# A change to a kernel

A Trainium2 kernel in raw Bass. Each change is traced through the code before it is run; then its result is given, and at the end why.

## The inputs

From the reference program:

~~~python
kernel_name = 'mk_gnn_ffn_d2_gnn_r8_5c246f'
~~~

The reference program's inputs, by name, type and shape:

~~~text
x: float32 [6250, 256]
src: int32 [206250]
dst: int32 [206250]
edge_weight: float32 [206250]
L0_gnn_W: float32 [256, 256]
L0_ffn_router_w1: float32 [256, 128]
L0_ffn_router_b1: float32 [128]
L0_ffn_router_w2: float32 [128, 6]
L0_ffn_router_b2: float32 [6]
L0_ffn_expert_w1: float32 [6, 256, 256]
L0_ffn_expert_b1: float32 [6, 256]
L0_ffn_expert_w2: float32 [6, 256, 256]
L0_ffn_expert_b2: float32 [6, 256]
L0_ffn_expert_w3: float32 [6, 256, 256]
L0_ffn_expert_b3: float32 [6, 256]
L1_gnn_W: float32 [2, 128, 256]
L1_gnn_b: float32 [2, 128]
L1_gnn_a: float32 [2, 256]
L1_ffn_gate_w: float32 [256, 16]
L1_ffn_gate_b: float32 [16]
L1_ffn_w1: float32 [16, 256, 512]
L1_ffn_b1: float32 [16, 512]
L1_ffn_w2: float32 [16, 512, 256]
L1_ffn_b2: float32 [16, 256]
L1_ffn_gamma: float32 [256]
L1_ffn_beta: float32 [256]
~~~

## The kernel

This version passes the check below. Parts that the changes do not touch are left out, as marked.

~~~python
from contextlib import ExitStack, contextmanager
import concourse.bass as bass
from concourse import mybir
ALU = mybir.AluOpType
ACT = mybir.ActivationFunctionType
AX = mybir.AxisListType
F32 = mybir.dt.float32
BF16 = mybir.dt.bfloat16
I32 = mybir.dt.int32
P = 128
EPS = 1e-5
SLOPE = 0.2
N, D, EDGES = 6250, 256, 206250
# ... lines 14 to 18 left out
CHUNK = 26
NCHUNK = LANE // CHUNK
BUCKETS = NT + 1
assert NCHUNK * CHUNK == LANE and NCHUNK % 2 == 0
GROUP = 256
GB = GROUP // P
RING = 8
# ... lines 26 to 31 left out
HD = D // 2
HW = HD + 1
# ... lines 34 to 64 left out
    def sem(name):
        own.append(nc.alloc_semaphore(name=name))
        return own[-1]
# ... lines 68 to 74 left out
def widen(ap, n):
    return ap.unsqueeze(2).to_broadcast([ap.shape[0], ap.shape[1], n])
def sort_and_project(nc, sem, bank, c, a, dram):
    with ExitStack() as ctx, stage(nc, sem) as (sem, pool_sem):
        sb = lambda n, s, d: ctx.enter_context(nc.sbuf_tensor(n, s, d))
        X, ident, tri, ones, iota = c["X"], c["ident"], c["tri"], c["ones"], c["iota"]
# ... lines 81 to 93 left out
        member = sb("member", [P, BUCKETS, CHUNK], F32)
        ranks = sb("ranks", [P, BUCKETS, CHUNK], F32)
        own = sb("own", [P, BUCKETS, CHUNK], F32)
        first_col = sb("first_col", [P, BUCKETS], F32)
        run = sb("run", [P, BUCKETS], F32)
# ... lines 99 to 153 left out
        psC = bank[1]
# ... lines 155 to 158 left out
        with nc.Block() as block:
            @block.sync
            def _(sp):
# ... lines 162 to 171 left out
                sp.dma_start(X[:, 0:NT - 1, :], a["x"][0:full, :].rearrange(
                    "(t p) d -> p t d", p=P)).then_inc(x_in, 16)
                sp.dma_start(X[0:LAST, NT - 1, :], a["x"][full:N, :]).then_inc(x_in, 16)
# ... lines 175 to 225 left out
            def _(dve):
                steps = Count()
                def link(ins):
                    ins.then_inc(dve_done, 1)
                    dve.wait_ge(dve_done, steps.next())
# ... lines 231 to 233 left out
                nc.vector.memset(X[:, NT - 1, :], 0.0).then_inc(pads_set, 1)
# ... lines 235 to 243 left out
                for b in range(BUCKETS):
                    link(nc.vector.tensor_scalar(hits[:, :], tile_h[:, :], float(b), None, ALU.is_equal,
# ... lines 246 to 250 left out
                link(nc.vector.tensor_scalar(groups_i[:, 0, :], psC[:, BUCKETS:2 * BUCKETS], float(GROUP - 1), None,
# ... lines 252 to 256 left out
                link(nc.vector.tensor_tensor_scan(group_end[:, :], ones[:, 0:BUCKETS], groups[:, :], 0.0,
                                                  ALU.mult, ALU.add))
                link(nc.vector.tensor_tensor(group_start[:, :], group_end[:, :], groups[:, :], ALU.subtract))
                link(nc.vector.memset(group_start[:, NT:NT + 1], float(NGROUP)))
                link(nc.vector.scalar_tensor_tensor(run[:, :], group_start[:, :], float(GROUP), psC[:, 0:BUCKETS],
                                                    ALU.mult, ALU.add))
                link(nc.vector.tensor_tensor(past[:, :, :], spread(group_end[:, 0:NT], NQ),
                                             widen(group_no[:, :], NT), ALU.is_le))
                link(nc.vector.tensor_reduce(tid_f[:, :], past[:, :, :], AX.X, ALU.add))
                nc.vector.tensor_scalar(tid_i[:, :], tid_f[:, :], float(NT - 1), None, ALU.min).then_inc(tid_ready, 1)
                def rank(t0, s, wait_slot):
                    link(nc.vector.tensor_tensor(member[:, :, :], bucket_iota[:, :, :],
                                                 spread(tile_f[:, bass.ds(t0, CHUNK)], BUCKETS), ALU.is_equal))
                    link(nc.vector.tensor_copy(first_col[:, :], member[:, :, 0]))
                    link(nc.vector.tensor_tensor(member[:, :, 0], member[:, :, 0], run[:, :], ALU.add))
                    link(nc.vector.tensor_tensor_scan(ranks[:, :, :].rearrange("p b t -> p (b t)"),
                                                      carry_mask[:, :, :].rearrange("p b t -> p (b t)"),
                                                      member[:, :, :].rearrange("p b t -> p (b t)"), 0.0,
                                                      ALU.mult, ALU.add))
                    link(nc.vector.tensor_copy(member[:, :, 0], first_col[:, :]))
                    nc.vector.tensor_copy(run[:, :], ranks[:, :, CHUNK - 1])
                    link(nc.vector.tensor_tensor(own[:, :, :], member[:, :, :], ranks[:, :, :], ALU.mult))
                    link(nc.vector.tensor_reduce(pos_f[:, :], own[:, :, :].rearrange("p b t -> p t b"), AX.X,
# ... lines 280 to 286 left out
                def step(i, first):
                    steps.enter(i, 2 * RANK_LINKS + 2 * 3 + 2, 0 if first else 1)
                    for s in range(2):
# ... lines 290 to 293 left out
                        link(nc.vector.bn_stats(stats[:, s, :], X[:, i * 2 + s, :]))
# ... lines 295 to 302 left out
                        nc.vector.tensor_scalar(xn[:, s, :], X[:, i * 2 + s, :], moments[:, s, 0:1],
                                                rstd[:, s:s + 1], ALU.subtract, ALU.mult).then_inc(xn_ready, 1)
# ... lines 305 to 310 left out
                link(nc.vector.bn_stats(stats[:, 0, :], X[:, t, :]))
# ... lines 312 to 317 left out
                nc.vector.tensor_scalar(xn[:, 0, :], X[:, t, :], moments[:, 0, 0:1],
                                        rstd[:, 0:1], ALU.subtract, ALU.mult).then_inc(xn_ready, 1)
# ... lines 320 to 352 left out
            def _(pe):
# ... lines 354 to 361 left out
                nc.tensor.matmul(psC[:, 0:BUCKETS], tri[:, :], lane_count[:, :], start=True, stop=True)
                nc.tensor.matmul(psC[:, BUCKETS:2 * BUCKETS], ones[:, :], lane_count[:, :], start=True,
# ... lines 364 to 385 left out
def gather_sum0(nc, sem, bank, c, dram):
    with ExitStack() as ctx, stage(nc, sem) as (sem, pool_sem):
        sb = lambda n, s, d: ctx.enter_context(nc.sbuf_tensor(n, s, d))
        X, iota, tid = c["X"], c["iota"], c["tid"]
        rec = sb("b_rec", [P, RING, GB, REC], I32)
        rec_f = rec[:, :, :, :].bitcast(F32)
        rows = sb("b_rows", [P, RING, GB, D], F32)
# ... lines 393 to 397 left out
        added = sem("b_added")
        turn = sem("b_turn")
        LAG = 4
        with nc.Block() as block:
# ... lines 402 to 411 left out
            def _(pool):
                def gather(i, k, first):
                    pool.wait_ge(rec_in[k], i * 16 + 16)
                    pool.sem_inc(turn, 1)
                    for e in range(GB):
                        nc.gpsimd.indirect_dma_start(
                            rows[:, k, e, :], None, dram["table0"][:, :],
# ... lines 419 to 421 left out
            def _(dve):
                def build(i, k):
                    dve.wait_ge(rec_in[k], i * 16 + 16)
                    for e in range(GB):
                        last = nc.vector.tensor_scalar(spot[:, k, e, :], iota[:, :], rec_f[:, k, e, 0:1],
                                                       rec_f[:, k, e, 1:2], ALU.is_equal, ALU.mult)
                    last.then_inc(spot_ready, 1)
                def add(i, k, very_first=False):
                    dve.wait_ge(summed, i * RING + (k + 1))
                    if not very_first:
                        dve.wait_ge(added, i * RING + k)
                    dve.sem_inc(turn, 1)
                    t = dve.value_load(tid[0:1, bass.ds(i * RING + k, 1)], min_val=0, max_val=NT - 1)
                    nc.vector.tensor_tensor(X[:, bass.ds(t, 1), :].rearrange("p a d -> p (a d)"),
                                            X[:, bass.ds(t, 1), :].rearrange("p a d -> p (a d)"),
                                            bank[k % RING][:, 0:D], ALU.add).then_inc(added, 1)
# ... lines 438 to 445 left out
            def _(pe):
                def total(i, k, first):
                    pe.wait_ge(spot_ready, i * RING + (k + 1))
                    if not first:
                        pe.wait_ge(added, i * RING + (k + 1 - RING))
                    pe.wait_ge(rows_in[k], (i + 1) * (16 * GB))
                    for e in range(GB):
                        last = nc.tensor.matmul(bank[k][:, 0:D], spot[:, k, e, :], rows[:, k, e, :],
# ... lines 454 to 469 left out
LOT = 7
NLOT = NT // LOT
assert NLOT * LOT == NT
# ... lines 473 to 478 left out
def each_tile(engine, jobs):
# ... lines 480 to 488 left out
    with engine.Fori(peel, NLOT) as i:
        lot(i)
    for s in range(longest):
        for job, lag in jobs:
            if s < lag:
                job(NLOT, s - lag)
def norm_all(nc, dve, link, steps, turn, X, stats, moments, mr, var_ready, dev_ready):
    with dve.Fori(0, NLOT) as i:
        steps.enter(i, 3)
        for s in range(LOT):
            last = nc.vector.bn_stats(stats[:, s, :], X[:, i * LOT + s, :])
# ... lines 500 to 507 left out
    steps.leave(NLOT)
# ... lines 509 to 511 left out
def route(nc, sem, bank, c, a, dram, layer, m):
    E = m["E"]
    L = layer
    hidden = "router_w1" in m
    with ExitStack() as ctx, stage(nc, sem) as (sem, pool_sem):
        sb = lambda n, s, d: ctx.enter_context(nc.sbuf_tensor(f"r{L}_{n}", s, d))
        X, ident, tri, ones = c["X"], c["ident"], c["tri"], c["ones"]
# ... lines 519 to 534 left out
        member = sb("member", [P, E, 2 * NT], F32)
        ranks = sb("ranks", [P, E, 2 * NT], F32)
        carry_mask = sb("carry_mask", [P, E, 2 * NT], F32)
        run = sb("run", [P, 6, E], F32)
# ... lines 539 to 569 left out
        psC = bank[7]
        NW = 4 if hidden else 2
        H_LAG, LOGIT_LAG = 1, (3 if hidden else 2)
        with nc.Block() as block:
            @block.sync
            def _(sp):
# ... lines 576 to 584 left out
                with sp.Fori(0, NLOT) as i:
# ... lines 586 to 593 left out
                for s in range(LOT):
                    sp.wait_ge(xn_out[s], 16 * NLOT)
# ... lines 596 to 602 left out
            def _(dve):
                steps = Count()
                def link(ins):
                    ins.then_inc(dve_done, 1)
                    dve.wait_ge(dve_done, steps.next())
                norm_all(nc, dve, link, steps, turn, X, stats, moments, mr, var_ready, dev_ready)
                def norm(i, s):
# ... lines 610 to 612 left out
                    nc.vector.tensor_scalar(xn[:, s, :], X[:, i * LOT + s, :], mr[:, bass.ds(i * LOT + s, 1), 0],
                                            mr[:, bass.ds(i * LOT + s, 1), 1], ALU.subtract,
                                            ALU.mult).then_inc(xn_ready, 1)
                def logit(i, s):
                    dve.wait_ge(l_summed, i * LOT + (s + 1))
                    dve.sem_inc(turn, 1)
                    nc.vector.tensor_tensor(logits[:, bass.ds(i * LOT + s, 1), :].rearrange("p a e -> p (a e)"),
                                            psL[s % LOT % RH], b2[:, :], ALU.add).then_inc(l_ready, 1)
                dve.wait_ge(w_in, 16 * NW)
                each_tile(dve, [(norm, 0), (logit, LOGIT_LAG + 1)])
                dve.wait_ge(l_ready, NT)
                dve.wait_ge(consts_set, 2)
                v = logits
                if m["softmax"]:
                    link(nc.vector.tensor_reduce(top[:, 0, :], logits[:, :, :], AX.X, ALU.max))
                    nc.vector.tensor_tensor(tmp[:, :, :], logits[:, :, :], widen(top[:, 0, :], E),
                                            ALU.subtract).then_inc(exp_asked, 1)
                    dve.wait_ge(exp_ready, 1)
                    link(nc.vector.tensor_reduce(top[:, 0, :], tmp[:, :, :], AX.X, ALU.add))
                    link(nc.vector.reciprocal(top[:, 1, :], top[:, 0, :]))
                    link(nc.vector.tensor_tensor(logits[:, :, :], tmp[:, :, :], widen(top[:, 1, :], E), ALU.mult))
                for k in range(2):
                    link(nc.vector.tensor_reduce(top[:, k, :], v[:, :, :], AX.X, ALU.max))
                    link(nc.vector.tensor_tensor(tmp[:, :, :], v[:, :, :], widen(top[:, k, :], E), ALU.is_equal))
                    link(nc.vector.tensor_tensor(tmp[:, :, :], tmp[:, :, :], eno[:, :, :], ALU.mult))
                    link(nc.vector.tensor_reduce(top[:, 2, :], tmp[:, :, :], AX.X, ALU.min))
                    link(nc.vector.tensor_tensor(hot[k][:, :, :], eno[:, :, :], widen(top[:, 2, :], E), ALU.is_equal))
                    if k == 0:
                        link(nc.vector.scalar_tensor_tensor(v[:, :, :], hot[0][:, :, :], -3.0e38, v[:, :, :],
                                                            ALU.mult, ALU.add))
                nc.vector.tensor_tensor(top[:, 2, :], top[:, 1, :], top[:, 0, :], ALU.subtract).then_inc(exp_asked, 1)
                dve.wait_ge(exp_ready, 2 if m["softmax"] else 1)
                link(nc.vector.tensor_scalar(top[:, 3, :], top[:, 2, :], 1.0, None, ALU.add))
                link(nc.vector.reciprocal(gates[:, 0, :], top[:, 3, :]))
                link(nc.vector.tensor_tensor(gates[:, 1, :], gates[:, 0, :], top[:, 2, :], ALU.mult))
                link(nc.vector.tensor_tensor(tmp[:, :, :], hot[0][:, :, :], widen(gates[:, 0, :], E), ALU.mult))
                link(nc.vector.tensor_tensor(gates_by[:, :, :], hot[1][:, :, :], widen(gates[:, 1, :], E), ALU.mult))
                link(nc.vector.tensor_tensor(gates_by[:, :, :], gates_by[:, :, :], tmp[:, :, :], ALU.add))
                for k in range(2):
                    link(nc.vector.tensor_copy(member[:, :, k * NT:(k + 1) * NT],
                                               hot[k][:, :, :].rearrange("p t e -> p e t")))
                link(nc.vector.tensor_reduce(run[:, 0, :], member[:, :, :], AX.X, ALU.add))
                dve.sem_inc(counted, 1)
                link(nc.vector.memset(carry_mask[:, :, :], 1.0))
                link(nc.vector.memset(carry_mask[:, :, 0], 0.0))
                dve.wait_ge(summed, 1)
                link(nc.vector.tensor_scalar(blocks_i[:, 0, :], psC[:, E:2 * E], float(P - 1), None, ALU.add))
                link(nc.vector.tensor_scalar(blocks_i[:, 1, :], blocks_i[:, 0, :], 7, None, ALU.arith_shift_right))
                link(nc.vector.tensor_copy(run[:, 1, :], blocks_i[:, 1, :]))
                link(nc.vector.tensor_tensor_scan(run[:, 2, :], ones[:, 0:E], run[:, 1, :], 0.0, ALU.mult, ALU.add))
                link(nc.vector.tensor_tensor(run[:, 3, :], run[:, 2, :], run[:, 1, :], ALU.subtract))
                link(nc.vector.scalar_tensor_tensor(run[:, 4, :], run[:, 3, :], float(P), psC[:, 0:E], ALU.mult, ALU.add))
                link(nc.vector.tensor_scalar(past[:, :], run[:, 2, :], block_no[:, :], None, ALU.is_le))
                link(nc.vector.tensor_reduce(eid_f[:, :], past[:, :], AX.X, ALU.add))
                nc.vector.tensor_scalar(eid_i[:, :], eid_f[:, :], float(E - 1), None, ALU.min).then_inc(eid_ready, 1)
                link(nc.vector.tensor_copy(run[:, 5, :], member[:, :, 0]))
                link(nc.vector.tensor_tensor(member[:, :, 0], member[:, :, 0], run[:, 4, :], ALU.add))
                link(nc.vector.tensor_tensor_scan(ranks[:, :, :].rearrange("p e t -> p (e t)"),
                                                  carry_mask[:, :, :].rearrange("p e t -> p (e t)"),
                                                  member[:, :, :].rearrange("p e t -> p (e t)"), 0.0,
                                                  ALU.mult, ALU.add))
                link(nc.vector.tensor_copy(member[:, :, 0], run[:, 5, :]))
                link(nc.vector.tensor_tensor(member[:, :, :], member[:, :, :], ranks[:, :, :], ALU.mult))
                link(nc.vector.tensor_reduce(ranks[:, 0, :], member[:, :, :].rearrange("p e t -> p t e"), AX.X, ALU.add))
                link(nc.vector.memset(pos[:, :, :], 0))
                link(nc.vector.tensor_scalar(pos[:, :, 0:NT], ranks[:, 0, :].rearrange("p (k t) -> p k t", k=2), -1.0,
                                             None, ALU.add))
            @block.scalar
            def _(act):
                act.dma_start(m["W0"][:, :, :, :], a[m["w"][0]].rearrange("e (k p) f -> p e k f", p=P)
                              ).then_inc(W0_in, 16)
                act.wait_ge(var_ready, 1)
                nc.scalar.activation(mr[:, :, 1], mr[:, :, 1], ACT.Sqrt).then_inc(dev_ready, 1)
                if hidden:
                    act.wait_ge(w_in, 16 * NW)
                def turned(i, s):
                    act.wait_ge(x_turned, i * LOT + (s + 1))
                    after(act, h_summed if hidden else l_summed, i * LOT + (s + 1 - LOT))
                    nc.scalar.activation(xT[:, s, :, :], psT[s % RT], ACT.Copy).then_inc(xT_ready, 1)
                def relu(i, s):
                    q = s % LOT
                    act.wait_ge(h_summed, i * LOT + (s + 1))
                    after(act, l_summed, i * LOT + (s + 1 - LOT))
                    nc.scalar.activation(rh[:, q, :], psH[q % RH], ACT.Relu, bias=b1[:, 0:1]).then_inc(rh_ready, 1)
                each_tile(act, [(turned, 0)] + [(relu, H_LAG)] * hidden)
                for n in range(2 if m["softmax"] else 1):
                    act.wait_ge(exp_asked, n + 1)
                    t = tmp[:, :, :] if n == 0 and m["softmax"] else top[:, 2, :]
                    nc.scalar.activation(t, t, ACT.Exp).then_inc(exp_ready, 1)
                act.wait_ge(W0_in, 16)
            @block.tensor
            def _(pe):
                pe.wait_ge(w_in, 16 * NW)
                def bank_free(sm, i, s, ring):
                    after(pe, sm, i * LOT + (s + 1 - s % LOT + before(s % LOT, ring)))
                def turn_x(i, s):
                    pe.wait_ge(xn_ready, i * LOT + (s + 1))
                    bank_free(xT_ready, i, s, RT)
                    for k in range(KD):
                        last = nc.tensor.transpose(psT[s % RT][:, k, :], xn[:, s, k * P:(k + 1) * P], ident[:, :])
                    last.then_inc(x_turned, 1)
                def sum_h(i, s):
                    q = s % LOT
                    pe.wait_ge(xT_ready, i * LOT + (s + 1))
                    bank_free(rh_ready, i, s, RH)
                    for k in range(KD):
                        last = nc.tensor.matmul(psH[q % RH], w1[:, k, :], xT[:, q, k, :], start=(k == 0),
                                                stop=(k == KD - 1))
                    last.then_inc(h_summed, 1)
                def sum_l(i, s):
                    q = s % LOT
# ... lines 724 to 735 left out
                nc.tensor.matmul(psC[:, 0:E], tri[:, :], run[:, 0, :], start=True, stop=True)
                nc.tensor.matmul(psC[:, E:2 * E], ones[:, :], run[:, 0, :], start=True,
                                 stop=True).then_inc(summed, 1)
def experts(nc, sem, bank, c, a, dram, layer, m):
    E, widths = m["E"], m["widths"]
    NL = len(widths) - 1
# ... lines 742 to 744 left out
    with ExitStack() as ctx, stage(nc, sem) as (sem, pool_sem):
# ... lines 746 to 774 left out
        psB = [psZ[n] for n in range(NL - 1)]
# ... lines 776 to 781 left out
        assert len(WPARTS) < NLOT
        with nc.Block() as block:
            @block.sync
            def _(sp):
                for n in range(NL - 1):
                    sp.dma_start(brow[n][:, :], a[m["b"][n]].rearrange("e (k p) -> (e k) p", p=P)).then_inc(b_in, 16)
                with sp.Fori(0, NLOT) as i:
# ... lines 789 to 810 left out
            def _(pool):
                with pool.Fori(0, NLOT) as i:
# ... lines 813 to 819 left out
                for s in range(LOT):
                    pool.wait_ge(sent[s], 32 * NLOT)
                pool.sem_inc(all_sent, 1)
            @block.vector
            def _(dve):
# ... lines 825 to 832 left out
                peeled(dve, NLOT, places)
# ... lines 834 to 842 left out
            def _(act):
# ... lines 844 to 847 left out
                for n in range(NL - 1):
                    act.wait_ge(b_turned, n + 1)
                    nc.scalar.activation(B[n][:, :, :].rearrange("p e k -> p (e k)"), psB[n][:, 0:NB[n]],
# ... lines 851 to 871 left out
            def _(pe):
                pe.wait_ge(b_in, 16 * (NL - 1))
                for n in range(NL - 1):
                    nc.tensor.transpose(psB[n][:, 0:NB[n]], brow[n][:, :],
# ... lines 876 to 917 left out
def combine(nc, sem, bank, c, a, dram, layer, m, out=None):
    E = m["E"]
    L = layer
    final = out is not None
    with ExitStack() as ctx, stage(nc, sem) as (sem, pool_sem):
        sb = lambda n, s, d: ctx.enter_context(nc.sbuf_tensor(f"c{L}_{n}", s, d))
        X, ident, ones = c["X"], c["ident"], c["ones"]
        gates, gates_by, pos = m["gates"], m["gates_by"], m["pos"]
        pos_ring = sb("pos_ring", [P, LOT, 2], I32)
        yr = sb("yr", [P, LOT, 2, D], F32)
# ... lines 928 to 930 left out
        diag = sb("diag", [P, LOT, 2, P], F32)
# ... lines 932 to 945 left out
        added = sem(f"c{L}_added")
# ... lines 947 to 949 left out
        inv_ready = sem(f"c{L}_inv_ready")
        turn = sem(f"c{L}_turn")
        psG = bank[0]
        psB = [bank[1 + r][:, 0:D] for r in range(2)]
        if final:
# ... lines 955 to 963 left out
        else:
            WIDE = ROW1 + 2
            W = sb("W", [HD, 2, D], F32)
            arow = sb("arow", [4, HD], F32)
            aT = sb("aT", [HD, 4], F32)
            brow = sb("brow", [2, HD], F32)
            bT = sb("bT", [HD, 2], F32)
# ... lines 971 to 997 left out
        NW = 3 if final else 6
        def whole(i, s):
            return X[:, bass.ds(i * LOT + s, 1), :].rearrange("p a d -> p (a d)")
        def normed(i, s):
            return w[:, s % LOT, :] if final else whole(i, s)
        with nc.Block() as block:
            @block.sync
            def _(sp):
                sp.dma_start(bl[:, :], a[m["b_last"]]).then_inc(w_in, 16)
                if final:
# ... lines 1008 to 1010 left out
                    def load(i, s):
                        after(sp, added, i * LOT + (s + 1 - LOT))
                        sp.dma_start(y[:, s, :], tile_rows(dram["xn"], i * LOT + s)).then_inc(xn_in[s], 16)
                    def store(i, s):
                        sp.wait_ge(tile_done, i * LOT + (s + 1))
                        t = i * LOT + s
                        if isinstance(t, int) and t == NT - 1:
                            sp.dma_start(out[t * P:N, :], X[0:LAST, t, :]).then_inc(stored, 16)
# ... lines 1019 to 1022 left out
                else:
# ... lines 1024 to 1027 left out
                    for h in range(2):
                        sp.dma_start(bias[0:1, h * HW:h * HW + HD], a["L1_gnn_b"][h:h + 1, :]).then_inc(w_in, 16)
# ... lines 1030 to 1038 left out
                    for s in range(LOT):
                        sp.wait_ge(row_out[s], 32 * NLOT)
            @block.gpsimd
            def _(pool):
                with pool.Fori(0, NLOT) as i:
                    for s in range(LOT):
                        pool.wait_ge(pos_ready, i * LOT + (s + 1))
                        pool.sem_inc(turn, 1)
                        for k in range(2):
                            nc.gpsimd.indirect_dma_start(
                                yr[:, s, k, :], None, dram["made"][:, :],
                                bass.IndirectOffsetOnAxis(pos_ring[:, s, k:k + 1], 0)).then_inc(rows_in[s], 16)
            @block.vector
            def _(dve):
# ... lines 1053 to 1059 left out
                if not final:
# ... lines 1061 to 1076 left out
                    for h in range(2):
                        dve.wait_ge(w_turned, h + 1)
                        nc.vector.tensor_copy(WX[:, :, h * HW:h * HW + HD], psX[:, 0:D].rearrange(
# ... lines 1080 to 1085 left out
                def add(i, s):
                    q = s % LOT
                    dve.wait_ge(summed, i * LOT + (s + 1))
                    dve.sem_inc(turn, 1)
                    place(i, s + LOT)
                    if final:
                        dve.wait_ge(xn_in[q], (i + s // LOT) * 16 + 16)
                        after(dve, scaled, i * LOT + (s + 1 - LOT))
                    dve.sem_inc(turn, 1)
                    nc.vector.tensor_tensor(normed(i, s), psB[q % 2], y[:, q, :] if final else whole(i, s),
                                            ALU.add).then_inc(added, 1)
                def take_stats(i, s):
                    dve.wait_ge(added, i * LOT + (s + 1))
                    dve.sem_inc(turn, 1)
                    nc.vector.bn_stats(stats[:, s % LOT, :], normed(i, s)).then_inc(stats_ready, 1)
                def aggregate(i, s):
                    dve.wait_ge(stats_ready, i * LOT + (s + 1))
                    dve.sem_inc(turn, 1)
                    nc.vector.bn_aggr(moments[:, s % LOT, :], stats[:, s % LOT, :]).then_inc(var_ready, 1)
                def invert(i, s):
                    q = s % LOT
                    dve.wait_ge(dev_ready, i * LOT + (s + 1))
                    nc.vector.reciprocal(rstd[:, q:q + 1], dev[:, q:q + 1]).then_inc(inv_ready, 1)
                def norm(i, s):
                    q = s % LOT
                    dve.wait_ge(inv_ready, i * LOT + (s + 1))
                    after(dve, x_turned, i * LOT + (s + 1 - LOT))
                    dve.sem_inc(turn, 1)
                    nc.vector.tensor_scalar(xn[:, q, :], whole(i, s), moments[:, q, 0:1], rstd[:, q:q + 1],
                                            ALU.subtract, ALU.mult).then_inc(xn_ready, 1)
                def center(i, s):
                    q = s % LOT
                    nc.vector.scalar_tensor_tensor(w[:, q, :], w[:, q, :], moments[:, q, 0:1], gamma[:, :],
                                                   ALU.subtract, ALU.mult).then_inc(centered, 1)
                def scale(i, s):
                    q = s % LOT
                    dve.wait_ge(inv_ready, i * LOT + (s + 1))
                    dve.wait_ge(centered, i * LOT + (s + 1))
                    dve.sem_inc(turn, 1)
                    nc.vector.scalar_tensor_tensor(whole(i, s), w[:, q, :], rstd[:, q:q + 1], whole(i, s),
                                                   ALU.mult, ALU.add).then_inc(scaled, 1)
                def shift(i, s):
                    dve.wait_ge(scaled, i * LOT + (s + 1))
                    dve.sem_inc(turn, 1)
                    nc.vector.tensor_tensor(whole(i, s), whole(i, s), beta[:, :], ALU.add).then_inc(tile_done, 1)
                def rows(i, s):
                    q = s % LOT
                    dve.wait_ge(projected, i * LOT + (s + 1))
                    after(dve, row_out[q], (i + s // LOT) * 32)
                    nc.vector.tensor_tensor(row[:, q, :], psR[q % 2], bias_rows[:, :], ALU.add).then_inc(row_ready, 1)
                ends = [(shift, 9), (scale, 8), (invert, 7), (center, 7)] if final else [(rows, 13), (norm, 9), (invert, 8)]
                each_tile(dve, ends + [(aggregate, 6), (take_stats, 5), (add, 4)])
            @block.scalar
            def _(act):
                act.wait_ge(eps_set, 1)
                def gates_of(i, s):
                    after(act, turned, i * LOT + (s + 1 - LOT))
                    act.sem_inc(turn, 1)
                    nc.scalar.activation(gs[:, s, :], gates_by[:, bass.ds(i * LOT + s, 1), :].rearrange(
                        "p a e -> p (a e)"), ACT.Copy).then_inc(gs_ready, 1)
                def spread_gates(i, s):
                    after(act, summed, i * LOT + (s + 1 - LOT))
                    act.sem_inc(turn, 1)
                    for k in range(2):
                        last = nc.scalar.activation(diag[:, s % LOT, k, :], ident[:, :], ACT.Copy,
                                                    scale=gates[:, k, bass.ds(i * LOT + s, 1)])
                    last.then_inc(diag_ready, 1)
                def gates_turned(i, s):
                    act.wait_ge(turned, i * LOT + (s + 1))
                    after(act, summed, i * LOT + (s + 1 - LOT))
                    nc.scalar.activation(gT[:, s % LOT, :], psG[0:E, 0:P], ACT.Copy).then_inc(gT_ready, 1)
                def root(i, s):
                    q = s % LOT
                    act.wait_ge(var_ready, i * LOT + (s + 1))
                    after(act, inv_ready, i * LOT + (s + 1 - LOT))
                    nc.scalar.activation(dev[:, q:q + 1], moments[:, q, 1:2], ACT.Sqrt,
                                         bias=eps[:, 0:1]).then_inc(dev_ready, 1)
                def x_copied(i, s):
                    act.wait_ge(x_turned, i * LOT + (s + 1))
                    after(act, projected, i * LOT + (s + 1 - LOT))
                    nc.scalar.activation(xT[:, s % LOT, :, :], psT[s % LOT % 2], ACT.Copy).then_inc(xT_ready, 1)
                def source_scores(i, s):
                    act.wait_ge(s_turned, i * LOT + (s + 1))
                    nc.scalar.activation(ss[:, s % LOT, :], psS, ACT.Copy).then_inc(ss_ready, 1)
                ends = [(root, 6)] if final else [(source_scores, 15), (x_copied, 11), (root, 7)]
                each_tile(act, ends + [(spread_gates, 2), (gates_turned, 2), (gates_of, 0)])
            @block.tensor
            def _(pe):
                pe.wait_ge(w_in, 16 * NW)
                if not final:
                    nc.tensor.transpose(psX[:, 0:4], arow[:, :], ident[0:4, 0:4]).then_inc(a_turned, 1)
                    pe.wait_ge(a_ready, 1)
                    nc.tensor.transpose(psX[:, 0:2], brow[:, :], ident[0:2, 0:2]).then_inc(b_turned, 1)
                    pe.wait_ge(a_ready, 2)
                    for h in range(2):
                        if h:
                            pe.wait_ge(w_ready, h)
                        nc.tensor.matmul(psX[0:1, 0:2], bT[:, h:h + 1], aT[:, 2 * h:2 * h + 2], start=True, stop=True)
                        for k in range(KD):
                            last = nc.tensor.matmul(psX[:, 16 * (k + 1):16 * (k + 1) + 2], W[:, h, k * P:(k + 1) * P],
                                                    aT[:, 2 * h:2 * h + 2], start=True, stop=True)
                        last.then_inc(ab_summed, 1)
                    for h in range(2):
                        pe.wait_ge(w_ready, 2 + h)
                        for k in range(KD):
                            last = nc.tensor.transpose(psX[:, k * P:(k + 1) * P], W[:, h, k * P:(k + 1) * P],
                                                       ident[:, :])
                        last.then_inc(w_turned, 1)
                    nc.tensor.matmul(psR[0], ones[0:1, :], bias[0:1, :], start=True, stop=True).then_inc(ab_summed, 1)
                    pe.wait_ge(w_ready, 5)
                def bank_free(sm, i, s, ring):
                    after(pe, sm, i * LOT + (s + 1 - s % LOT + before(s % LOT, ring)))
                def turn_gates(i, s):
                    pe.wait_ge(gs_ready, i * LOT + (s + 1))
                    bank_free(gT_ready, i, s, 1)
                    nc.tensor.transpose(psG[0:E, 0:P], gs[:, s % LOT, :], ident[:, :]).then_inc(turned, 1)
                def total(i, s):
                    q = s % LOT
                    pe.wait_ge(gT_ready, i * LOT + (s + 1))
                    bank_free(added, i, s, 2)
                    nc.tensor.matmul(psB[q % 2], gT[:, q, :], bl[:, :], start=True, stop=False)
                    pe.wait_ge(diag_ready, i * LOT + (s + 1))
                    pe.wait_ge(rows_in[q], (i + s // LOT) * 32 + 32)
                    for k in range(2):
                        last = nc.tensor.matmul(psB[q % 2], diag[:, q, k, :], yr[:, q, k, :], start=False, stop=(k == 1))
                    last.then_inc(summed, 1)
                def turn_x(i, s):
                    q = s % LOT
                    pe.wait_ge(xn_ready, i * LOT + (s + 1))
                    bank_free(xT_ready, i, s, 2)
                    for k in range(KD):
                        last = nc.tensor.transpose(psT[q % 2][:, k, :], xn[:, q, k * P:(k + 1) * P], ident[:, :])
                    last.then_inc(x_turned, 1)
                def project(i, s):
                    q = s % LOT
                    pe.wait_ge(xT_ready, i * LOT + (s + 1))
                    bank_free(row_ready, i, s, 2)
                    for k in range(KD):
                        last = nc.tensor.matmul(psR[q % 2], xT[:, q, k, :], WX[:, k, :], start=(k == 0),
                                                stop=(k == KD - 1))
                    last.then_inc(projected, 1)
                def turn_scores(i, s):
                    pe.wait_ge(row_ready, i * LOT + (s + 1))
                    bank_free(ss_ready, i, s, 1)
                    nc.tensor.transpose(psS, row[:, s % LOT, ROW1:WIDE], ident[:, :]).then_inc(s_turned, 1)
                ends = [] if final else [(turn_scores, 14), (project, 12), (turn_x, 10)]
                each_tile(pe, ends + [(total, 3), (turn_gates, 1)])
def gather_heads(nc, sem, bank, c, dram, acc):
    with ExitStack() as ctx, stage(nc, sem) as (sem, pool_sem):
        sb = lambda n, s, d: ctx.enter_context(nc.sbuf_tensor(f"g_{n}", s, d))
        iota, tid = c["iota"], c["tid"]
        rec = sb("rec", [P, RING, GB, REC], I32)
        rec_f = rec[:, :, :, :].bitcast(F32)
        rows = sb("rows", [P, RING, GB, ROW1], F32)
        spot = sb("spot", [P, RING, GB, P], F32)
        scaled = sb("scaled", [P, RING, GB, 2, P], F32)
        ss = sb("ss", [P, RING, 2, P], F32)
        picked = sb("picked", [P, GB, 2, P], F32)
        own = sb("own", [P, RING, GB, 2], F32)
        score = sb("score", [P, RING, GB, 2], F32)
        leaky = sb("leaky", [P, RING, GB, 2], F32)
        e_ = sb("e", [P, RING, GB, 2], F32)
        last_rows = sb("last_rows", [P, 1], F32)
        rec_in = [sem(f"g_rec_in{k}") for k in range(RING)]
        ss_in = [sem(f"g_ss_in{k}") for k in range(RING)]
        rows_in = [pool_sem(f"g_rows_in{k}") for k in range(RING)]
        pad_set = sem("g_pad_set")
        acc_set = sem("g_acc_set")
        spot_ready = sem("g_spot_ready")
        own_ready = sem("g_own_ready")
        score_ready = sem("g_score_ready")
        leaky_ready = sem("g_leaky_ready")
# ... lines 1258 to 1260 left out
        added = sem("g_added")
        turn = sem("g_turn")
        SCORE_LAG, ADD_LAG = 2, 5
        with nc.Block() as block:
# ... lines 1265 to 1278 left out
            def _(pool):
# ... lines 1280 to 1283 left out
                def gather(i, k, first):
                    pool.wait_ge(rec_in[k], i * 16 + 16)
                    pool.sem_inc(turn, 1)
                    for e in range(GB):
                        nc.gpsimd.indirect_dma_start(
                            rows[:, k, e, :], None, dram["table1"][:, :],
# ... lines 1290 to 1292 left out
            def _(dve):
# ... lines 1294 to 1296 left out
                for h in range(2):
                    nc.vector.tensor_copy(acc[:, NT - 1, h * HW + HD:h * HW + HW],
# ... lines 1299 to 1306 left out
                def pick(i, k, very_first):
# ... lines 1308 to 1310 left out
                    for e in range(GB):
                        for h in range(2):
                            last = nc.vector.scalar_tensor_tensor(picked[:, e, h, :], iota[:, :],
                                                                  rec_f[:, k, e, 0:1], ss[:, k, h, :], ALU.is_equal,
                                                                  ALU.mult, accum_out=own[:, k, e, h:h + 1])
                    last.then_inc(own_ready, 1)
                def rate(i, k):
# ... lines 1318 to 1320 left out
                    nc.vector.tensor_tensor(score[:, q, :, :], own[:, q, :, :],
                                            rows[:, q, :, ROW1 - 2:ROW1], ALU.add).then_inc(score_ready, 1)
                def leak(i, k):
                    q = k % RING
                    dve.wait_ge(score_ready, i * RING + (k + 1))
                    nc.vector.scalar_tensor_tensor(leaky[:, q, :, :], score[:, q, :, :], SLOPE, score[:, q, :, :],
                                                   ALU.mult, ALU.max).then_inc(leaky_ready, 1)
                def add(i, k, very_first=False):
                    dve.wait_ge(summed, i * RING + (k + 1))
                    if not very_first:
                        dve.wait_ge(added, i * RING + k)
# ... lines 1332 to 1334 left out
                    nc.vector.tensor_tensor(at, at, bank[k % RING][:, 0:2 * HW], ALU.add).then_inc(added, 1)
# ... lines 1336 to 1342 left out
                        leak(i, k - SCORE_LAG)
                    if not first or k >= ADD_LAG:
                        add(i, k - ADD_LAG, first and k == ADD_LAG)
                each_group(dve, step)
                done = NGROUP % RING
                for k in range(done - SCORE_LAG, done):
                    rate(NGROUP // RING, k)
                    leak(NGROUP // RING, k)
                for k in range(done - ADD_LAG, done):
                    add(NGROUP // RING, k)
            @block.scalar
            def _(act):
                def scale(i, k, first):
                    act.wait_ge(leaky_ready, i * RING + (k + 1))
                    nc.scalar.activation(e_[:, k, :, :], leaky[:, k, :, :], ACT.Exp, scale=-1.0).then_inc(e_ready, 1)
                    act.wait_ge(e_ready, i * RING + (k + 1))
                    act.wait_ge(spot_ready, i * RING + (k + 1))
                    for e in range(GB):
                        for h in range(2):
                            last = nc.scalar.activation(scaled[:, k, e, h, :], spot[:, k, e, :], ACT.Copy,
                                                        scale=e_[:, k, e, h:h + 1])
                    last.then_inc(scaled_ready, 1)
                each_group(act, scale)
            @block.tensor
            def _(pe):
                def total(i, k, first):
                    pe.wait_ge(scaled_ready, i * RING + (k + 1))
                    if not first:
                        pe.wait_ge(added, i * RING + (k + 1 - RING))
                    pe.wait_ge(rows_in[k], (i + 1) * (16 * GB))
                    for e in range(GB):
                        for h in range(2):
                            last = nc.tensor.matmul(bank[k][:, h * HW:(h + 1) * HW], scaled[:, k, e, h, :],
                                                    rows[:, k, e, h * HW:(h + 1) * HW], start=(e == 0 and h == 0),
                                                    stop=(e == GB - 1), skip_group_check=True)
                    last.then_inc(summed, 1)
                each_group(pe, total)
def finish_heads(nc, sem, c, acc):
    with ExitStack() as ctx, stage(nc, sem) as (sem, pool_sem):
        sb = lambda n, s, d: ctx.enter_context(nc.sbuf_tensor(f"f_{n}", s, d))
        X = c["X"]
        by_head = acc[:, :, :].rearrange("p t (h w) -> p t h w", h=2)
        inv = sb("inv", [P, NT, 2], F32)
        mean = sb("mean", [P, 2, LOT, 2, HD], F32)
        grown_exp = sb("grown_exp", [P, 2, LOT, 2, HD], F32)
        inv_ready = sem("f_inv_ready")
        mean_ready = sem("f_mean_ready")
        exp_ready = sem("f_exp_ready")
# ... lines 1391 to 1403 stand in the diff
                    nc.vector.scalar_tensor_tensor(r, e, 1.0, r, ALU.min, ALU.add).then_inc(grown, 1)
                    dve.wait_ge(grown, i + 1)
                    xs = X[:, i * LOT:(i + 1) * LOT, :].rearrange("p t d -> p (t d)")
                    nc.vector.scalar_tensor_tensor(xs, r, -1.0, xs, ALU.add, ALU.add).then_inc(added, 1)
            @block.scalar
            def _(act):
                act.wait_ge(inv_ready, 1)
                for i in range(NLOT):
# ... lines 1412 to 1423 stand in the diff
                    nc.scalar.activation(flat(mean[:, s, :, :, :]), flat(mean[:, s, :, :, :]),
                                         ACT.Relu).then_inc(relu_ready, 1)
def build(nc, a, out):
    with ExitStack() as ctx:
        def sb(name, shape, dt):
            return ctx.enter_context(nc.sbuf_tensor(name, shape, dt))
        def sem(name):
            return ctx.enter_context(nc.semaphore(name))
        bank = [ctx.enter_context(nc.psum_tensor(f"bank{b}", [P, 512], F32)) for b in range(8)]
        dram = {
            "sorted_edges": nc.dram_tensor("sorted_edges", (FILLS * P * FILL, REC), I32).ap(),
            "table0": nc.dram_tensor("table0", (NT * P, D), F32).ap(),
            "table1": nc.dram_tensor("table1", (NT * P, ROW1), F32).ap(),
            "source_score": nc.dram_tensor("source_score", (NT, 2 * P), F32).ap(),
            "xn": nc.dram_tensor("dram_xn", (NT * P, D), F32).ap(),
            "sent": nc.dram_tensor("dram_sent", (BLOCKS_MAX * P, D), F32).ap(),
            "eid": nc.dram_tensor("dram_eid", (P,), I32).ap(),
            "group_tile": nc.dram_tensor("group_tile", (-(-NGROUP // P) * P,), I32).ap(),
        }
        c = {
            "X": sb("X", [P, NT, D], F32),
            "ident": sb("ident", [P, P], F32),
            "tri": sb("tri", [P, P], F32),
            "ones": sb("ones", [P, P], F32),
            "iota": sb("iota", [P, P], F32),
            "tid": sb("tid", [1, NGROUP], I32),
        }
        sort_and_project(nc, sem, bank, c, a, dram)
        gather_sum0(nc, sem, bank, c, dram)
        for layer in range(2):
            if layer == 1:
                with nc.sbuf_tensor("acc", [P, NT, 2 * HW], F32) as acc:
                    gather_heads(nc, sem, bank, c, dram, acc)
                    finish_heads(nc, sem, c, acc)
            with ExitStack() as inner:
                m = dict(MOE[layer])
                tensor = lambda n, s, d: inner.enter_context(nc.sbuf_tensor(f"m{layer}_{n}", s, d))
                dram["made"] = nc.dram_tensor(f"dram_made{layer}", (m["blocks"] * P, D), F32).ap()
                m["gates"] = tensor("gates", [P, 2, NT], F32)
                m["gates_by"] = tensor("gates_by", [P, NT, m["E"]], F32)
                m["pos"] = tensor("pos", [P, 2, NT + LOT], I32)
                m["eid"] = tensor("eid", [1, P], I32)
                m["W0"] = tensor("W0", [P, m["E"], D // P, m["widths"][1]], F32)
                route(nc, sem, bank, c, a, dram, layer, m)
                experts(nc, sem, bank, c, a, dram, layer, m)
# ... lines 1469 to 1488 left out
~~~

## The check

Each version is built for the chip and then run in the instruction-level simulator with its race detector on. The run must end, and the outputs must be finite and agree with the reference within bounds. A version can fail by a data race, a semaphore race, a deadlock, NaN or inf, wrong values, a read of memory that it has not written, or a refusal by the build. The simulator fills memory that was never written with NaN and refuses most reads of bytes that still belong to an earlier tile.

## Change 1, to the kernel above

~~~diff
--- before.py
+++ after.py
@@ -1391,13 +1391,24 @@
         relu_ready = sem("f_relu_ready")
         grown = sem("f_grown")
         added = sem("f_added")
+        DVE_TILES = 2
         def flat(t):
             return t.rearrange("p t h n -> p (t h n)")
         with nc.Block() as block:
             @block.vector
             def _(dve):
                 nc.vector.reciprocal(inv[:, :, :], by_head[:, :, :, HD]).then_inc(inv_ready, 1)
+                dve.wait_ge(inv_ready, 1)
+                def divide(i):
+                    if i >= 2:
+                        dve.wait_ge(added, i - 1)
+                    for t in range(LOT - DVE_TILES, LOT):
+                        nc.vector.tensor_tensor(mean[:, i % 2, t, :, :], by_head[:, i * LOT + t, :, 0:HD],
+                                                widen(inv[:, i * LOT + t, :], HD), ALU.mult).then_inc(mean_ready, 1)
+                divide(0)
                 for i in range(NLOT):
+                    if i + 1 < NLOT:
+                        divide(i + 1)
                     s = i % 2
                     e, r = flat(grown_exp[:, s, :, :, :]), flat(mean[:, s, :, :, :])
                     dve.wait_ge(relu_ready, i + 1)
@@ -1412,12 +1423,12 @@
                     s = i % 2
                     if i >= 2:
                         act.wait_ge(added, i - 1)
-                    for t in range(LOT):
+                    for t in range(LOT - DVE_TILES):
                         for h in range(2):
                             last = nc.scalar.activation(mean[:, s, t, h, :], by_head[:, i * LOT + t, h, 0:HD], ACT.Copy,
                                                         scale=inv[:, i * LOT + t, h:h + 1])
                     last.then_inc(mean_ready, 1)
-                    act.wait_ge(mean_ready, i + 1)
+                    act.wait_ge(mean_ready, (i + 1) * (1 + DVE_TILES))
                     nc.scalar.activation(flat(grown_exp[:, s, :, :, :]), flat(mean[:, s, :, :, :]),
                                          ACT.Exp).then_inc(exp_ready, 1)
                     act.wait_ge(exp_ready, i + 1)
~~~

### Trace

1. The diff, hunk by hunk.
 - Constants in `finish_heads`: adds `DVE_TILES = 2`, a split of each lot of `LOT = 7` tiles.
 - Vector block: adds `dve.wait_ge(inv_ready, 1)`, a function `divide(i)`, a call `divide(0)` before the loop, and `divide(i + 1)` at the head of each trip but the last. It touches `mean[:, i % 2, 5:7]`, `by_head`, `inv`, `mean_ready` and `added`.
 - Scalar block: the tile loop shrinks from 7 to 5 tiles per lot.
 - Scalar block: the wait becomes `mean_ready >= (i + 1) * 3`.

2. Sizes. N = 6250 and P = 128 give NT = 49, and `assert NLOT * LOT == NT` gives NLOT = 7. `mean` is `[P, 2, 7, 2, 128]`, two slots. Slot `i % 2` serves lot i. No buffer is added, so space does not change.

3. Is the new operand shape legal? The output `mean[:, i % 2, t, :, :]` is `[P, 2, 128]`. `by_head[:, i * LOT + t, :, 0:HD]` is `[P, 2, 128]` with a head step of HW = 129. `inv[:, i * LOT + t, :]` is `[P, 2]`, and `widen` makes it `[P, 2, 128]` with a zero step. All are fp32 in SBUF, all span 128 partitions from partition 0, and the Vector engine takes two SBUF tensor inputs. The largest tile index is 6 * 7 + 6 = 48, inside NT. This closes.

4. Is `inv` written before `divide(0)` reads it? `reciprocal(...).then_inc(inv_ready, 1)` is followed by `dve.wait_ge(inv_ready, 1)` on the same engine. The Trainium skill's VectorE page warns that the flush between operations does not make a same-engine read after write safe; the added wait supplies what it asks for. The scalar engine waits on the same value, 1, from that one increment. This closes.

5. Do the two engines cover the lot without overlap? The scalar loop `range(LOT - DVE_TILES)` writes tiles 0 to 4 and `divide` writes tiles 5 and 6. Together they make the seven tiles that `flat(mean[:, s, :, :, :])` reads. This closes.

6. Can `divide` overwrite a slot still in use? `divide(2)` runs in trip 1 and writes slot 0, last used by lot 0. It waits `added >= 1`. The increment of `added` for lot 0 sits on the last `scalar_tensor_tensor` that reads `r`, the slot 0 buffer. That operation comes after `relu_ready >= 1`, hence after the Relu and the reads before it. For lot 6 the wait is `added >= 5`, the completion of lot 4, the previous user of slot 0. Slot reuse closes.

7. Can it deadlock? `divide(i + 1)` in trip i waits for `added >= i`, which trip i - 1 has issued already on the same engine. Increments of `mean_ready` over the run are 7 * 2 = 14 from the vector engine and 7 from the scalar engine, 21 in all. The last wait is 7 * 3 = 21. Every wait is reachable.

8. Does `mean_ready >= (i + 1) * 3` mean that lot i is complete? The lines are `ALU.mult).then_inc(mean_ready, 1)` twice per lot on the vector engine, `last.then_inc(mean_ready, 1)` once per lot on the scalar engine, and the one wait on the scalar engine. The intended sum for lot 0 is 2 + 1 = 3.
 - Before its first `relu_ready` wait, the vector engine issues `divide(0)` and also `divide(1)`. With i = 1, `if i >= 2` is false, so `divide(1)` has no wait. That gives 4 increments with no dependence on the scalar engine's tile work.
 - The scalar engine's wait for lot 0 asks for 3. The two increments of lot 0 plus the first of lot 1 meet it with no scalar increment.

9. Does the scalar engine's own order rescue that? Its activations on tiles 0 to 4 are issued before the wait, but issue is not completion, and the wait was there to make `Exp` follow the last of them. The Trainium skill's PSUM page says that the sequencer waits only for earlier instructions to be dispatched, not to complete. The VectorE page reports a stale same-engine read for a ScalarE accumulator output without a semaphore. So `Exp` over `flat(mean[:, s, ...])` may read tiles 0 to 4 while the activations that write them are in flight.

10. Middle trip, i = 3. The vector engine may have finished `divide(4)`, as that only needs `added >= 3`. Its count is 5 * 2 = 10. The scalar engine has 3 earlier increments, from lots 0 to 2. The sum is 13, and the wait asks for 12. It passes without the scalar increment of lot 3. In general the count is 2(i + 2) + i = 3i + 4 against 3i + 3.

11. Last trip, i = 6. No `divide(7)` exists, so the vector count stops at 14; with 6 earlier scalar increments the sum is 20, below 21. That trip alone is sound. Trips 0 to 5 are ambiguous.

12. Which side is likely ahead in trip 0? The vector engine issues four operations of 256 elements; the scalar engine issues ten activations of 128 elements, each with a `[128,1]` pointer scale. By the skill's ScalarE page each costs about 280 ns + 107 ns when isolated, overlapping by about 93 ns, so near 3 µs in all. By the VectorE page's add formula `(N+151)/0.96`, the four vector operations need about 1.7 µs. The surplus increments tend to arrive first, so the ambiguity is also likely to be acted out.

13. Are later operations ordered? Relu follows `exp_ready`, and the vector tail follows `relu_ready` and `grown`. Those counts come from one producer each in the visible lines. They add no separate fault, though they inherit the broken start of `Exp`.

14. Weighing. Shapes, coverage, slot reuse and totals hold. The fault is `mean_ready`, one counter fed by two engines, one of which runs a lot ahead: the wait for 3 can be met by increments of different lots. The unordered read of `mean` by `Exp` is the data race that follows from it. The wait itself is ambiguous on every schedule in which `divide(1)` is not held back, and nothing holds it. The forecast is a semaphore race on `mean_ready` in lot 0, with a data race on `mean` as the second possibility.

Verdict before the run: it fails with a semaphore race (chance of passing: 4 in 100).

### Result

The version failed with a semaphore race.

~~~text
SemaphoreRace: Activation (I-9011) waits for semaphore $101 f_mean_ready >= 3, which can be met by DVE (I-8950) (incremented it to 1), DVE (I-8951) (incremented it to 2), DVE (I-8952) (incremented it to 3) and also by DVE (I-8950) (incremented it to 1), DVE (I-8951) (incremented it to 2), Activation (I-9009) (incremented it to 5): on hardware the wait may pass after either.
~~~

## Trying a fix

Step 8 found this: the refused wait is lot 0's `f_mean_ready >= 3`. I-8950 and I-8951 are lot 0's divides, I-8952 lot 1's first, and I-9009 lot 0's scalar increment, here the fifth. Each producer needs its own count; no other printed wait mixes two engines.

~~~diff
--- before.py
+++ after.py
@@ -1390,4 +1390,5 @@
         exp_ready = sem("f_exp_ready")
         relu_ready = sem("f_relu_ready")
+        divided = sem("f_divided")
         grown = sem("f_grown")
         added = sem("f_added")
@@ -1405,5 +1406,5 @@
                     for t in range(LOT - DVE_TILES, LOT):
                         nc.vector.tensor_tensor(mean[:, i % 2, t, :, :], by_head[:, i * LOT + t, :, 0:HD],
-                                                widen(inv[:, i * LOT + t, :], HD), ALU.mult).then_inc(mean_ready, 1)
+                                                widen(inv[:, i * LOT + t, :], HD), ALU.mult).then_inc(divided, 1)
                 divide(0)
                 for i in range(NLOT):
@@ -1429,5 +1430,6 @@
                                                         scale=inv[:, i * LOT + t, h:h + 1])
                     last.then_inc(mean_ready, 1)
-                    act.wait_ge(mean_ready, (i + 1) * (1 + DVE_TILES))
+                    act.wait_ge(mean_ready, i + 1)
+                    act.wait_ge(divided, (i + 1) * DVE_TILES)
                     nc.scalar.activation(flat(grown_exp[:, s, :, :, :]), flat(mean[:, s, :, :, :]),
                                          ACT.Exp).then_inc(exp_ready, 1)
~~~

Each count now has one producer. The vector engine's increments for lot `i + 1` come after those of lot `i`, so running ahead cannot replace a counted one. Totals are 7 for `mean_ready` and 14 for `divided`, matching the last waits. One more semaphore is used. Slot reuse still rests on `added`. The remaining risk is a fault in code that the early stop left unrun, or in the left-out lines; a pass is likely. Chance of passing: 93 in 100.

The patched version passed the check.

The pass confirms that one semaphore per producer removes the refused ambiguity; the patched version was not run on a chip. The patch cures the fault and keeps the 5 and 2 split and `divide(i + 1)` running ahead. Its cost is one more semaphore. "Each producer needs its own count" is too strong: holding `divide` back would also serve. "No other printed wait mixes two engines" covers printed increments alone; those for `consts_set` are left out.

## Why change 1 failed

For a wait for at least a count, an increment that it did not count is safe if it is ordered after the wait, or after the increments that the wait counted. The first increment of lot `i + 1` follows lot `i`'s vector increments but neither the scalar increment of lot `i` nor the wait. Before the change the printed increments of `mean_ready` came from the scalar engine alone, which waited on each lot's count before issuing the next lot.

On a chip the wait could pass early, by the message. Whether `Exp` would then read stale values of tiles 0 to 4 is not run and unclear: the VectorE page gives a ScalarE stale read for an accumulator output used as the next `scale`, which is not the access here.

The trace in hindsight. The forecast was right. Step 8 decided it, and the recount agrees in step 10 (10 + 3 = 13 against 12) and step 11 (14 + 6 = 20 against 21).

The result settles step 12's doubt for the simulated run: the scalar increment came after four vector ones. The data race on `mean` in step 14 was not reported, so the run does not show it; the patched version does not have it, because both waits precede `Exp`. Step 9 leans on a PSUM page passage about an increment on a trailing `nop`, so it does not show a stale read here.

To carry over. When work is split between two engines and both increment one semaphore, check whether the engine that runs ahead can meet the wait with increments of a later lot; if it can, give each producer its own semaphore and wait, or order the later increments after the wait or after all the increments that it counts.
